# A change to a kernel

A Trainium2 kernel in Tile for eight cores. Each change is traced through the code before it is run; then its result is given, and at the end why.

## The inputs

From the reference program:

~~~python
kernel_name = 'mk_audio_tower_d1_tok_audfeat1024_r4_675259'
~~~

The reference program's inputs, by name, type and shape, before any split over the cores:

~~~text
x: bfloat16 [8, 750, 256]
L0_tok_W: bfloat16 [256, 768]
L0_tok_b: bfloat16 [256]
L0_attn_Wk: bfloat16 [256, 256]
L0_attn_Wq: bfloat16 [256, 256]
L0_attn_Wv: bfloat16 [256, 256]
L0_attn_Wp: bfloat16 [256, 256]
L0_attn_bp: bfloat16 [256]
L0_ffn_w1: bfloat16 [4, 256, 1024]
L0_ffn_b1: bfloat16 [4, 1024]
L0_ffn_w2: bfloat16 [4, 1024, 256]
L0_ffn_b2: bfloat16 [4, 256]
L0_ffn_wr: bfloat16 [256, 4]
L0_ffn_br: bfloat16 [4]
~~~

## The kernel

This version passes the check below.

~~~python
import numpy as np
import ml_dtypes
import concourse.bass as bass
import concourse.tile as tile
from concourse import mybir
from concourse.libnrt import PhysicalAddress, get_dma_mask_from_physical, logical_to_physical_core_id
BF = mybir.dt.bfloat16
F32 = mybir.dt.float32
ACT = mybir.ActivationFunctionType
ALU = mybir.AluOpType
AX = mybir.AxisListType
ENG = mybir.EngineType
T = 744
TS = [128, 128, 128, 128, 128, 104]
Q0 = [0, 384]
QN = [384, 360]
EXP_SET = "natural_log_exp_and_others"
GELU_SET = "gelu_and_others"
def input_shard_spec():
    return {"x": (("core_a", "core_b", "hbm"), None, None)}
def _consts():
    ident = np.eye(128, dtype=np.float32)
    mix = np.zeros((3, 128, 128), np.float32)
    onesp = np.zeros((3, 128, 128), np.float32)
    for k in range(3):
        for a in range(4):
            for b in range(4):
                if a != b:
                    mix[k, 32 * a, 32 * b + k] = 1.0
        for b in range(4):
            onesp[k, 0:4, 32 * b + k] = 1.0
    row0 = np.zeros((128, 128), np.float32)
    row0[0, :] = 1.0
    return np.concatenate([ident, row0, *mix, *onesp], axis=1).astype(ml_dtypes.bfloat16)
def _cf():
    p = np.arange(128)
    even = ((p % 32) < 16).astype(np.float32)
    tri = np.zeros((4, 4), np.float32)
    for e in range(4):
        for j in range(e):
            tri[e, j] = 1.0
    eps = np.full((128, 1), 1e-5, np.float32)
    hm = (p[:, None] // 16 == np.arange(8)[None, :]).astype(np.float32)
    return np.concatenate(
        [even[:, None], 1 - even[:, None], np.tile(tri.reshape(1, 16), (128, 1)), eps, hm], axis=1
    ).astype(np.float32)
def kernel(tc, ins, outs):
    nc = tc.nc
    out = outs[0]
    x = ins["x"]
    V, S, G, PE = nc.vector, nc.scalar, nc.gpsimd, nc.tensor
    cdram = nc.inline_tensor(_consts(), name="kconst_bf")
    cfdram = nc.inline_tensor(_cf(), name="kconst_f")
    with (
        tc.sbuf_pool(name="per", bufs=1) as per,
        tc.sbuf_pool(name="work", bufs=2) as work,
        tc.sbuf_pool(name="pp", bufs=3) as pp,
        tc.psum_pool(name="psS", bufs=2) as psS,
        tc.psum_pool(name="psO", bufs=1) as psO,
        tc.psum_pool(name="psM", bufs=1) as psM,
        tc.psum_pool(name="psF", bufs=2) as psF,
    ):
        cb = per.tile([128, 8, 128], BF, name="cb")
        cf = per.tile([128, 27], F32, name="cf")
        xs = per.tile([128, 6, 256], BF, name="xs")
        tw = per.tile([128, 2, 768], BF, name="tw")
        aw = per.tile([128, 4, 2, 256], BF, name="aw")
        w1 = [per.tile([128, 2, 1024], BF, name=f"w1_{e}") for e in range(4)]
        w2 = [per.tile([128, 8, 256], BF, name=f"w2_{e}") for e in range(4)]
        b1r = per.tile([32, 128], BF, name="b1r")
        b2r = per.tile([4, 256], BF, name="b2r")
        wr = per.tile([128, 2, 4], BF, name="wr")
        bb = per.tile([128, 2, 256], BF, name="bb")
        brb = per.tile([128, 4], BF, name="brb")
        xT = [per.tile([128, 2, 512], BF, name="xTa"), per.tile([128, 2, 384], BF, name="xTb")]
        twT = per.tile([128, 6, 256], BF, name="twT")
        awT = [per.tile([128, 2, 256], BF, name=f"awT{i}") for i in range(4)]
        h = [per.tile([128, 256], F32, name=f"h{i}") for i in range(6)]
        h2 = [per.tile([128, 256], F32, name=f"hr{i}") for i in range(6)]
        lgs = [per.tile([128, 3, 4], F32, name=f"lgs{i}") for i in range(2)]
        sels = [per.tile([128, 3, 4], F32, name=f"sels{i}") for i in range(2)]
        anchor = [per.tile([128, 1], F32, name=f"anc{i}") for i in range(2)]
        hn = [per.tile([128, 3, 256], BF, name=f"hn{i}") for i in range(2)]
        hnT = [per.tile([128, 2, 384], BF, name=f"hnT{i}") for i in range(2)]
        qT = [per.tile([128, 2, 384], BF, name=f"qT{i}") for i in range(2)]
        kT = [per.tile([128, 2, 2, 384], BF, name=f"kT{i}") for i in range(2)]
        v1 = [per.tile([128, 3, 16, 17], BF, name=f"v1_{i}") for i in range(2)]
        b1c = per.tile([128, 32], F32, name="b1c")
        gpad = per.tile([128, 32], BF, name="gpad")
        cg = per.tile([128, 256], BF, name="cg")
        dmat = per.tile([128, 3, 256], BF, name="dmat")
        y = [per.tile([128, 3, 256], BF, name=f"y{i}") for i in range(2)]
        yT = [per.tile([128, 2, 384], BF, name=f"yT{i}") for i in range(2)]
        xnT = [per.tile([128, 2, 384], BF, name=f"xnT{i}") for i in range(2)]
        gt = [per.tile([128, 3, 4], F32, name=f"gt{i}") for i in range(2)]
        gp = [per.tile([128, 4, 32], BF, name=f"gp{i}") for i in range(2)]
        ot = [per.tile([128, 3, 256], BF, name=f"ot{i}") for i in range(2)]
        hT = [[per.tile([128, 8, 384], BF, name=f"hT{e}")] for e in range(4)]
        rcs = [per.tile([128, 2, 3, 8, 1], F32, name=f"rc{i}") for i in range(2)]
        flag = [per.tile([1, 1], mybir.dt.int32, name=f"flag{i}") for i in range(2)]
        every = per.tile([128, 8, 6, 256], BF, name="every")
        warm = per.tile([128, 512], BF, name="warm")
        V.memset(warm[:], 0.0)
        nc.sync.dma_start(xs[:, 0:2, :], x[0, 0:256, :].rearrange("(t p) d -> p t d", p=128))
        nc.scalar.dma_start(cb[:, 0:2, :], cdram[:, 0:256].rearrange("p (k c) -> p k c", c=128))
        nc.sync.dma_start(xs[:, 2:4, :], x[0, 256:512, :].rearrange("(t p) d -> p t d", p=128))
        nc.scalar.dma_start(tw[:], ins["L0_tok_W"][:, :].rearrange("(c p) d -> p c d", p=128))
        for i, n in ((0, "Wq"), (1, "Wk"), (2, "Wv"), (3, "Wp")):
            nc.sync.dma_start(aw[:, i, :, :], ins["L0_attn_" + n][:, :].rearrange("(c p) d -> p c d", p=128))
        V.memset(bb[:], 0.0)
        G.dma_start(cf[:], cfdram[:, :])
        nc.sync.dma_start(bb[0:1, 0, :], ins["L0_tok_b"][:].unsqueeze(0))
        nc.sync.dma_start(xs[:, 4, :], x[0, 512:640, :])
        nc.sync.dma_start(xs[0:110, 5, :], x[0, 640:750, :])
        nc.sync.dma_start(bb[0:1, 1, :], ins["L0_attn_bp"][:].unsqueeze(0))
        nc.sync.dma_start(b1r[:], ins["L0_ffn_b1"][:, :].rearrange("e (m p) -> (e m) p", p=128))
        nc.sync.dma_start(wr[:], ins["L0_ffn_wr"][:, :].rearrange("(c p) e -> p c e", p=128))
        nc.sync.dma_start(brb[:], ins["L0_ffn_br"][:].unsqueeze(0).broadcast_to([128, 4]))
        for e in range(4):
            nc.sync.dma_start(w1[e][:], ins["L0_ffn_w1"][e, :, :].rearrange("(c p) h -> p c h", p=128))
        nc.sync.dma_start(b2r[:], ins["L0_ffn_b2"][:, :])
        nc.sync.dma_start(cb[:, 2:8, :], cdram[:, 256:1024].rearrange("p (k c) -> p k c", c=128))
        for e in range(4):
            nc.sync.dma_start(w2[e][:], ins["L0_ffn_w2"][e, :, :].rearrange("(m p) d -> p m d", p=128))
        ident = cb[:, 0, :]
        row0 = cb[:, 1, :]
        onesc = per.tile([128, 1], BF, name="onesc")
        V.memset(onesc[:], 1.0)
        V.memset(v1[0][:, :, :, 16:17], 1.0)
        V.memset(v1[1][:, :, :, 16:17], 1.0)
        G.memset(cg[:], 0.0)
        G.memset(gp[0][:], 0.0)
        G.memset(gp[1][:], 0.0)
        G.memset(ot[1][:, 2, :], 0.0)
        V.memset(rcs[0][:], 1.0)
        V.memset(rcs[1][:], 1.0)
        man = tc.manual_schedule(engines={ENG.Activation})
        man.__enter__()
        S.preload_act_table_set(EXP_SET)
        def big(dt=F32, n=512):
            return psS.tile([128, 2, n], dt, name="S", tag="S")
        def misc(shape, dt=F32):
            return psM.tile(shape, dt, name="m", tag="m")
        def fbank(shape, dt=F32):
            return psF.tile(shape, dt, name="f", tag="f")
        def xpose_x(g):
            tl = range(0, 4) if g == 0 else range(4, 6)
            p = big(BF, 1024) if g == 0 else misc([128, 2, 256], BF)
            for c in range(2):
                for k, i in enumerate(tl):
                    n = 128 if i < 5 else 110
                    PE.transpose(p[:, c, k * 128:k * 128 + n], xs[0:n, i, c * 128:(c + 1) * 128], ident[0:n, 0:n])
            w = 512 if g == 0 else 238
            if g == 0:
                V.tensor_copy(xT[0][:, 0, :], p[:, 0, 0:w])
                S.copy(xT[0][:, 1, :], p[:, 1, 0:w])
            else:
                V.tensor_copy(xT[1][:, :, 0:128], xT[0][:, :, 384:512])
                V.tensor_copy(xT[1][:, :, 128:128 + w], p[:, :, 0:w])
        def xpose_tw():
            p = big(BF, 1024)
            for o in range(2):
                for k in range(6):
                    PE.transpose(p[:, o, k * 128:(k + 1) * 128], tw[:, o, k * 128:(k + 1) * 128], ident)
            V.tensor_copy(twT[:, :, 0:128], p[:, 0, 0:768].rearrange("p (k o) -> p k o", k=6))
            S.copy(twT[:, :, 128:256], p[:, 1, 0:768].rearrange("p (k o) -> p k o", k=6))
        def xpose_aw(w0, e0, e1):
            p = big(BF, 1024)
            for m in range(2):
                for o in range(2):
                    for c in range(2):
                        PE.transpose(p[:, m, (c * 2 + o) * 128:(c * 2 + o + 1) * 128], aw[:, w0 + m, o, c * 128:(c + 1) * 128], ident)
            for m, e in ((0, e0), (1, e1)):
                dst, src = awT[w0 + m][:].rearrange("p c q -> p (c q)"), p[:, m, 0:512]
                if e == "v":
                    V.tensor_copy(dst, src)
                else:
                    S.copy(dst, src)
        def conv(hf, w):
            st = work.tile([128, 3, 6], F32, name="st")
            mv = work.tile([128, 3, 2], F32, name="mv")
            rs = work.tile([128, 3], F32, name="rs")
            if hf == 1:
                V.memset(mv[:], 1.0)
            for k in range(3):
                n = TS[3 * hf + k]
                hk = h[3 * hf + k]
                p = fbank([128, 256])
                pk = p[0:n, :]
                PE.matmul(pk, row0[:, 0:n], bb[:, 0, :], start=True, stop=False)
                for j in range(3):
                    for c in range(2):
                        t0 = k * 128 + 3 * j
                        PE.matmul(pk, xT[hf][:, c, t0:t0 + n], twT[:, j * 2 + c, :], start=False, stop=(j == 2 and c == 1))
                V.bn_stats(st[0:n, k, :], pk)
                if hf == 0:
                    S.copy(hk[0:n, :], pk)
                else:
                    V.tensor_copy(hk[0:n, :], pk)
                V.bn_aggr(mv[0:n, k, :], st[0:n, k, :])
            S.activation(rs[:], mv[:, :, 1], ACT.Ln, bias=cf[:, 18:19])
            S.activation(rs[:], rs[:], ACT.Exp, scale=-0.5)
            for k in range(3):
                n = TS[3 * hf + k]
                V.tensor_scalar(hn[hf][0:n, k, :], h[3 * hf + k][0:n, :], mv[0:n, k, 0:1], rs[0:n, k:k + 1], op0=ALU.subtract, op1=ALU.mult)
        def xpose(dst, src, hf, psum):
            for c in range(2):
                for k in range(3):
                    n = TS[3 * hf + k]
                    PE.transpose(psum[:, c, k * 128:k * 128 + n], src[0:n, k, c * 128:(c + 1) * 128], ident[0:n, 0:n])
            V.tensor_copy(dst[:, :, 0:QN[hf]], psum[:, :, 0:QN[hf]])
        def qk(hf, hg):
            n = QN[hf]
            for w in range(2):
                p = fbank([128, 384])
                for c in range(2):
                    PE.matmul(p[:, 0:n], awT[w][:, c, hg * 128:(hg + 1) * 128], hnT[hf][:, c, 0:n], start=(c == 0), stop=(c == 1))
                if w == 0:
                    if hf == 0 and hg == 0:
                        S.copy(qT[hf][:, hg, 0:n], p[:, 0:n])
                    else:
                        V.tensor_copy(qT[hf][:, hg, 0:n], p[:, 0:n])
                else:
                    V.tensor_scalar(kT[hf][:, hg, 0, 0:n], p[:, 0:n], cf[:, 0:1], None, op0=ALU.mult)
                    if True:
                        V.tensor_scalar(kT[hf][:, hg, 1, 0:n], p[:, 0:n], cf[:, 1:2], None, op0=ALU.mult)
        def vproj(hf):
            for k in range(3):
                n = TS[3 * hf + k]
                p = fbank([128, 256])
                for c in range(2):
                    PE.matmul(p[0:n, :], hnT[hf][:, c, k * 128:k * 128 + n], awT[2][:, c, :], start=(c == 0), stop=(c == 1))
                V.tensor_copy(v1[hf][0:n, k, :, 0:16], p[0:n, :].rearrange("p (h d) -> p h d", h=16))
        UNITS = [
            [[(0, 0, 384)], [(1, 128, 256), (2, 256, 128)]],
            [[(0, 0, 360)], [(1, 0, 360)], [(2, 0, 360)], [(3, 0, 360)], [(4, 128, 232), (5, 256, 104)]],
        ]
        po_t = {}
        def unit_qk(hf, hg, pr, u):
            par, s0 = pr // 2, 2 * (pr % 2)
            st = big()
            for a in range(2):
                off = 0
                for (kt, qo, n) in UNITS[hf][u]:
                    sp, kn = 32 * (s0 + a), TS[kt]
                    PE.matmul(
                        st[0:kn, a, off:off + n],
                        kT[kt // 3][sp:sp + 32, hg, par, (kt % 3) * 128:(kt % 3) * 128 + kn],
                        qT[hf][sp:sp + 32, hg, qo:qo + n],
                        start=True, stop=True, tile_position=(sp, 0), skip_group_check=True,
                    )
                    off += n
            return st
        def unit_exp(hf, u, st, P):
            off = 0
            for (kt, qo, n) in UNITS[hf][u]:
                kn = TS[kt]
                S.activation(P[0:kn, :, kt, qo:qo + n], st[0:kn, :, off:off + n], ACT.Exp, scale=0.25)
                off += n
                if kt >= 3 * hf:
                    G.affine_select(
                        P[0:kn, :, kt, qo:qo + kn], P[0:kn, :, kt, qo:qo + kn],
                        pattern=[[0, 2], [1, kn]], compare_op=ALU.is_ge, fill=0.0, base=0, channel_multiplier=-1,
                    )
        def av(hf, hg, pr, P, a):
            par, s0 = pr // 2, 2 * (pr % 2)
            if (hf, hg) not in po_t:
                po_t[hf, hg] = psO.tile([128, 3, 136], F32, name="po", tag="po")
            po = po_t[hf, hg]
            hl = 2 * (s0 + a) + par
            for qt in range(3):
                g = hf * 3 + qt
                n = TS[g]
                for kt in range(g + 1):
                    kn = TS[kt]
                    PE.matmul(
                        po[0:n, qt, hl * 17:hl * 17 + 17],
                        P[0:kn, a, kt, qt * 128:qt * 128 + n],
                        v1[kt // 3][0:kn, kt % 3, hg * 8 + hl, :],
                        start=(kt == 0), stop=(kt == g), skip_group_check=True,
                    )
        def norm(hf, hg):
            po = po_t[hf, hg]
            pv = po[:].rearrange("p t (h d) -> p t h d", d=17)
            rc = rcs[hf][:, hg]
            for (a, b, n) in ([(0, 3, 128)] if hf == 0 else [(0, 2, 128), (2, 3, 104)]):
                V.reciprocal(rc[0:n, a:b], pv[0:n, a:b, :, 16:17])
                V.tensor_tensor(
                    y[hf][0:n, a:b, hg * 128:(hg + 1) * 128].rearrange("p t (h d) -> p t h d", d=16),
                    pv[0:n, a:b, :, 0:16], rc[0:n, a:b].broadcast_to([n, b - a, 8, 16]), op=ALU.mult)
        def check(hf):
            r = rcs[hf][:].rearrange("p a b c d -> p (a b c d)")
            mm = work.tile([128, 2], F32, name="mm")
            ok = work.tile([128, 2], F32, name="ok")
            bad = work.tile([128, 1], BF, name="bad")
            V.tensor_reduce(mm[:, 0:1], r, axis=AX.X, op=ALU.max)
            V.tensor_reduce(mm[:, 1:2], r, axis=AX.X, op=ALU.min)
            V.tensor_scalar(ok[:, 0:1], mm[:, 0:1], 1e20, None, op0=ALU.is_le)
            V.tensor_scalar(ok[:, 1:2], mm[:, 1:2], 1e-30, ok[:, 0:1], op0=ALU.is_ge, op1=ALU.mult)
            V.tensor_scalar(bad[:], ok[:, 1:2], -1.0, 1.0, op0=ALU.mult, op1=ALU.add)
            pf = misc([1, 1])
            PE.matmul(pf[:], bad[:], onesc[:], start=True, stop=True)
            V.tensor_copy(flag[hf][:], pf[:])
        def safe_attention(hf):
            wk = [min(384, T - 384 * b) for b in range(hf + 1)]
            with tc.For_i(0, 8, 1) as hl:
                for hg in range(2):
                    qm = work.tile([128, 384], BF, name="qm")
                    V.tensor_scalar(qm[:, 0:QN[hf]], qT[hf][:, hg, 0:QN[hf]], cf[:, bass.ds(hl + 19, 1)], None, op0=ALU.mult)
                    for qt in range(3):
                        g = 3 * hf + qt
                        n = TS[g]
                        st = big()
                        for b in range(hf + 1):
                            w = min(wk[b], 128 * (g + 1) - 384 * b)
                            for par in range(2):
                                PE.matmul(st[0:n, b, 0:w], qm[:, qt * 128:qt * 128 + n], kT[b][:, hg, par, 0:w],
                                          start=(par == 0), stop=(par == 1))
                        nk = min(T, 128 * (g + 1))
                        sc = work.tile([128, 768], F32, name="sc")
                        for b in range(hf + 1):
                            w = min(wk[b], nk - 384 * b)
                            V.tensor_copy(sc[0:n, 384 * b:384 * b + w], st[0:n, b, 0:w])
                        G.affine_select(sc[0:n, 128 * g:128 * g + n], sc[0:n, 128 * g:128 * g + n], pattern=[[-1, n]],
                                        compare_op=ALU.is_ge, fill=-3e38, base=0, channel_multiplier=1)
                        mx = work.tile([128, 1], F32, name="mx")
                        V.tensor_reduce(mx[0:n], sc[0:n, 0:nk], axis=AX.X, op=ALU.max)
                        V.tensor_scalar(sc[0:n, 0:nk], sc[0:n, 0:nk], mx[0:n], None, op0=ALU.subtract)
                        pq = work.tile([128, 768], BF, name="pq")
                        S.activation(pq[0:n, 0:nk], sc[0:n, 0:nk], ACT.Exp, scale=0.25)
                        pt = psS.tile([128, 8, 128], BF, name="S", tag="S")
                        for kt in range(g + 1):
                            kn = TS[kt]
                            PE.transpose(pt[0:kn, kt, 0:n], pq[0:n, 128 * kt:128 * kt + kn], ident[0:n, 0:n])
                        ptb = work.tile([128, 6, 128], BF, name="ptb")
                        if g == 5:
                            V.tensor_copy(ptb[:, 0:5, 0:n], pt[:, 0:5, 0:n])
                            V.tensor_copy(ptb[0:104, 5, 0:n], pt[0:104, 5, 0:n])
                        else:
                            V.tensor_copy(ptb[:, 0:g + 1, 0:n], pt[:, 0:g + 1, 0:n])
                        po = psO.tile([128, 17], F32, name="po", tag="po")
                        for kt in range(g + 1):
                            kn = TS[kt]
                            PE.matmul(po[0:n, :], ptb[0:kn, kt, 0:n], v1[kt // 3][0:kn, kt % 3, bass.ds(hl + 8 * hg, 1), :].rearrange("p h d -> p (h d)"), start=(kt == 0), stop=(kt == g))
                        rq = work.tile([128, 1], F32, name="rq")
                        V.reciprocal(rq[0:n], po[0:n, 16:17])
                        V.tensor_scalar(y[hf][0:n, qt, bass.ds(hl * 16 + 128 * hg, 16)], po[0:n, 0:16], rq[0:n], None, op0=ALU.mult)
        def guard(hf):
            nonlocal man
            man.__exit__(None, None, None)
            rv = nc.values_load(flag[hf][:], min_val=0, max_val=128)
            with tc.If(rv != 0, preferred_fallthrough_block=False):
                safe_attention(hf)
                for c in range(2):
                    y_xpose(hf, c)
                mv, rs = proj(hf)
                xn = ln2(hf, mv, rs)
                xn_xpose(hf, xn)
            man = tc.manual_schedule(engines={ENG.Activation})
            man.__enter__()
            S.copy(anchor[hf][:], xnT[hf][:, 0, 0:1])
        def y_xpose(hf, c):
            pt = misc([128, 384], BF)
            for k in range(3):
                n = TS[3 * hf + k]
                PE.transpose(pt[:, k * 128:k * 128 + n], y[hf][0:n, k, c * 128:(c + 1) * 128], ident[0:n, 0:n])
            V.tensor_copy(yT[hf][:, c, 0:QN[hf]], pt[:, 0:QN[hf]])
        def proj(hf):
            st = work.tile([128, 3, 6], F32, name="st")
            mv = work.tile([128, 3, 2], F32, name="mv")
            rs = work.tile([128, 3], F32, name="rs")
            if hf == 1:
                V.memset(mv[:], 1.0)
            pb = psO.tile([128, 2, 256], F32, name="po", tag="po") if hf == 1 else None
            for k in range(3):
                i = 3 * hf + k
                n = TS[i]
                p = pb[0:n, k, :] if hf == 1 and k < 2 else fbank([128, 256])[0:n, :]
                PE.matmul(p, row0[:, 0:n], bb[:, 1, :], start=True, stop=False, skip_group_check=True)
                for c in range(2):
                    PE.matmul(p, yT[hf][:, c, k * 128:k * 128 + n], awT[3][:, c, :], start=False, stop=(c == 1), skip_group_check=True)
                V.tensor_tensor(h2[i][0:n, :], p, h[i][0:n, :], op=ALU.add)
                V.bn_stats(st[0:n, k, :], h2[i][0:n, :])
                V.bn_aggr(mv[0:n, k, :], st[0:n, k, :])
            return mv, rs
        def ln2(hf, mv, rs):
            S.activation(rs[:], mv[:, :, 1], ACT.Ln, bias=cf[:, 18:19])
            S.activation(rs[:], rs[:], ACT.Exp, scale=-0.5)
            xn = work.tile([128, 3, 256], BF, name="xn")
            for k in range(3):
                i = 3 * hf + k
                n = TS[i]
                V.tensor_scalar(xn[0:n, k, :], h2[i][0:n, :], mv[0:n, k, 0:1], rs[0:n, k:k + 1], op0=ALU.subtract, op1=ALU.mult)
            return xn
        def xn_xpose(hf, xn):
            pt = misc([128, 2, 384], BF)
            xpose(xnT[hf], xn, hf, pt)
        def router(hf):
            lg, sel = lgs[hf], sels[hf]
            if hf == 1:
                V.memset(lg[:], 0.0)
            pl = misc([128, 3, 4])
            for k in range(3):
                n = TS[3 * hf + k]
                for c in range(2):
                    PE.matmul(pl[0:n, k, :], xnT[hf][:, c, k * 128:k * 128 + n], wr[:, c, :], start=(c == 0), stop=(c == 1))
            for (a, b, n) in ([(0, 3, 128)] if hf == 0 else [(0, 2, 128), (2, 3, 104)]):
                V.tensor_tensor(lg[0:n, a:b, :], pl[0:n, a:b, :], brb[0:n].unsqueeze(1).broadcast_to([n, b - a, 4]), op=ALU.add)
            cmp = work.tile([128, 3, 4, 4], F32, name="cmp")
            eq = work.tile([128, 3, 4, 4], F32, name="eq")
            sm = work.tile([128, 3, 1], F32, name="sm")
            sl_ = work.tile([128, 3, 4], F32, name="sl_")
            lj = lg[:].unsqueeze(2).broadcast_to([128, 3, 4, 4])
            le = lg[:].unsqueeze(3).broadcast_to([128, 3, 4, 4])
            tri = cf[:, 2:18].rearrange("p (a b) -> p a b", a=4).unsqueeze(1).broadcast_to([128, 3, 4, 4])
            V.tensor_tensor(cmp[:], lj, le, op=ALU.is_gt)
            V.tensor_tensor(eq[:], lj, le, op=ALU.is_equal)
            V.tensor_tensor(eq[:], eq[:], tri, op=ALU.mult)
            V.tensor_tensor(cmp[:], cmp[:], eq[:], op=ALU.add)
            V.tensor_reduce(sel[:], cmp[:], axis=AX.X, op=ALU.add)
            V.tensor_scalar(sel[:], sel[:], 1.5, None, op0=ALU.is_lt)
            V.tensor_tensor(sl_[:], sel[:], lg[:], op=ALU.mult)
            V.tensor_reduce(sm[:], sl_[:], axis=AX.X, op=ALU.add)
            V.scalar_tensor_tensor(lg[:], lg[:], 2.0, sm[:].broadcast_to([128, 3, 4]), op0=ALU.mult, op1=ALU.subtract)
        def gates(hf):
            sel = sels[hf]
            th = work.tile([128, 3, 4], F32, name="th")
            S.activation(th[:], lgs[hf][:], ACT.Tanh, scale=0.5)
            V.tensor_scalar(th[:], th[:], 0.5, 0.5, op0=ALU.mult, op1=ALU.add)
            V.tensor_tensor(gt[hf][:], th[:], sel[:], op=ALU.mult)
            V.tensor_copy(gp[hf][:, :, 0:3], gt[hf][:].rearrange("p t e -> p e t"))
        def base(hf):
            p = misc([128, 128], BF)
            PE.transpose(p[:], gp[hf][:].rearrange("p a b -> p (a b)"), ident)
            gT = work.tile([128, 128], BF, name="gT")
            V.tensor_copy(gT[:], p[:])
            for k in range(3):
                n = TS[3 * hf + k]
                p2 = misc([128, 256])
                PE.matmul(p2[:], gT[:], dmat[:, k, :], start=True, stop=True)
                V.tensor_tensor(h2[3 * hf + k][0:n, :], p2[0:n, :], h2[3 * hf + k][0:n, :], op=ALU.add)
        def expert_consts():
            pc = misc([128, 256])
            for e in range(4):
                for m in range(8):
                    PE.matmul(pc[32 * e:32 * e + 1, :], gpad[:, e * 8 + m:e * 8 + m + 1], w2[e][:, m, :], start=(m == 0), stop=(m == 7), tile_position=(0, 32 * e))
            for e in range(4):
                V.tensor_copy(cg[32 * e:32 * e + 1, :], pc[32 * e:32 * e + 1, :])
            for k in range(3):
                pd = misc([128, 256])
                PE.matmul(pd[:], cb[:, 2 + k, :], cg[:], start=True, stop=False)
                PE.matmul(pd[:], cb[0:4, 5 + k, :], b2r[:], start=False, stop=True)
                V.tensor_copy(dmat[:, k, :], pd[:])
        def b1prep():
            pb = misc([128, 32], BF)
            PE.transpose(pb[:], b1r[:], ident[0:32, 0:32])
            V.tensor_copy(b1c[:], pb[:])
        def ffn1(hf, e, mp):
            qn = QN[hf]
            p = big()
            for a in range(2):
                m = 2 * mp + a
                for c in range(2):
                    PE.matmul(p[:, a, 0:qn], w1[e][:, c, m * 128:(m + 1) * 128], xnT[hf][:, c, 0:qn], start=(c == 0), stop=(c == 1))
            for a in range(2):
                m = 2 * mp + a
                S.activation(hT[e][0][:, m, 0:qn], p[:, a, 0:qn], ACT.Gelu, bias=b1c[:, e * 8 + m:e * 8 + m + 1])
        def ffn2(hf, e, k, alt=False):
            i = 3 * hf + k
            n = TS[i]
            p = fbank([128, 256])
            for m in range(8):
                PE.matmul(p[0:n, :], hT[e][0][:, m, k * 128:k * 128 + n], w2[e][:, m, :], start=(m == 0), stop=(m == 7))
            o = h2[i][0:n, :] if e < 3 else ot[hf][0:n, k, :]
            V.scalar_tensor_tensor(o, p[0:n, :], gt[hf][0:n, k, e:e + 1], h2[i][0:n, :], op0=ALU.mult, op1=ALU.add)
        pw = fbank([128, 512])
        for _ in range(9):
            PE.matmul(pw[:], warm[:, 0:128], warm[:], start=True, stop=True)
        xpose_x(0)
        xpose_tw()
        xpose_aw(0, "v", "s")
        conv(0, None)
        xpose_aw(2, "s", "s")
        xpose(hnT[0], hn[0], 0, misc([128, 2, 384], BF))
        qk(0, 0)
        fillers = []
        def fill(n=1):
            for _ in range(n):
                if fillers:
                    fillers.pop(0)()
        pend = []
        def flush(n=99):
            for _ in range(n):
                if pend:
                    pend.pop(0)()
        def attn_block(hf, hg, d, nfill):
            prs = (2 * d, 2 * d + 1)
            nkt = 3 * hf + 3
            nu = len(UNITS[hf])
            Ps = [pp.tile([128, 2, nkt, 384], BF, name="P", tag="P") for _ in prs]
            for u in range(nu):
                sts = [unit_qk(hf, hg, pr, u) for pr in prs]
                for st, P in zip(sts, Ps):
                    unit_exp(hf, u, st, P)
                flush(-(-len(pend) // (nu - u)))
                fill(nfill)
            for pr, P in zip(prs, Ps):
                for a in range(2):
                    pend.append(lambda hf=hf, hg=hg, pr=pr, P=P, a=a: av(hf, hg, pr, P, a))
            if d == 1:
                pend.append(lambda hf=hf, hg=hg: norm(hf, hg))
        fillers += [lambda: (vproj(0), qk(0, 1)), lambda: (xpose_x(1), conv(1, None)),
                    lambda: (xpose(hnT[1], hn[1], 1, misc([128, 2, 384], BF)), qk(1, 0)),
                    lambda: vproj(1), lambda: (qk(1, 1), b1prep())]
        for hg in range(2):
            for d in range(2):
                attn_block(0, hg, d, 1)
        pend += [lambda: y_xpose(0, 1), lambda: check(0)]
        fill(99)
        y_xpose(0, 0)
        st = {}
        def f_proj(hf):
            st["mv"] = proj(hf)
        def f_ln2(hf):
            st["xn"] = ln2(hf, *st["mv"])
            xn_xpose(hf, st["xn"])
        fillers += [lambda: None, lambda: None, lambda: None, lambda: f_proj(0), lambda: None, lambda: f_ln2(0)]
        attn_block(1, 0, 0, 1)
        attn_block(1, 0, 1, 1)
        fill(99)
        guard(0)
        S.preload_act_table_set(GELU_SET)
        S.activation(gpad[:], b1c[:], ACT.Gelu)
        for mp in range(4):
            ffn1(0, 0, mp)
        router(0)
        gates(0)
        for e in range(1, 3):
            for mp in range(4):
                ffn1(0, e, mp)
            if e == 1:
                expert_consts()
                base(0)
        S.preload_act_table_set(EXP_SET)
        fillers += [lambda e=e, k=k: ffn2(0, e, k) for e in range(3) for k in range(3)]
        attn_block(1, 1, 0, 1)
        y_xpose(1, 0)
        attn_block(1, 1, 1, 1)
        flush()
        y_xpose(1, 1)
        check(1)
        f_proj(1)
        S.preload_act_table_set(GELU_SET)
        for mp in range(4):
            ffn1(0, 3, mp)
        fill(99)
        S.preload_act_table_set(EXP_SET)
        f_ln2(1)
        for k in range(3):
            ffn2(0, 3, k)
        guard(1)
        S.preload_act_table_set(GELU_SET)
        for mp in range(4):
            ffn1(1, 0, mp)
        router(1)
        gates(1)
        base(1)
        for e in range(1, 4):
            for mp in range(4):
                ffn1(1, e, mp)
                if mp < 3:
                    ffn2(1, e - 1, mp)
        for k in range(3):
            ffn2(1, 3, k)
        man.__exit__(None, None, None)
        parts = [(0, 0, 3), (1, 0, 1), (1, 1, 2), (1, 2, 3)]
        def root_of(arm):
            base = arm.logical - arm.logical % 8
            return logical_to_physical_core_id(base, arm.node_id_4, trn_type="TRN2")
        with tc.collective(replica_groups=[list(range(8))], shared_outs=[every[:]], sems=len(parts)) as cc:
            for arm in tc.SwitchCoreId([ENG.Pool, ENG.SP], n=512):
                rank = arm.logical % 8
                dst = root_of(arm)
                if rank != 0:
                    pa = PhysicalAddress.from_phys(dst, node_id=arm.node_id_4)
                    mask = get_dma_mask_from_physical(arm.pa.phys, dst)
                    for i, (hf, a, b) in enumerate(parts):
                        cc.remote_dma(
                            every[:, rank, 3 * hf + a:3 * hf + b, :].rearrange("p t d -> p (t d)"),
                            ot[hf][:, a:b, :].rearrange("p t d -> p (t d)"),
                            remote_sem=cc.sems[i], pid=pa.pnc, routing_id=pa.rid, dma_engine_mask=mask)
                else:
                    cc.wait_entry_barrier(synchronizes=[every[:]])
                    total = sum(
                        get_dma_mask_from_physical(
                            logical_to_physical_core_id(arm.logical + r, arm.node_id_4, trn_type="TRN2"), dst).bit_count()
                        for r in range(1, 8))
                    for i, (hf, a, b) in enumerate(parts):
                        for t in range(a, b):
                            g = 3 * hf + t
                            n = TS[g]
                            nc.sync.dma_start(out[0, g * 128:g * 128 + n, :], ot[hf][0:n, t, :])
                        cc.wait_inc(cc.sems[i], total, acquire=[every[:, 1:8, 3 * hf + a:3 * hf + b, :]])
                        for t in range(a, b):
                            g = 3 * hf + t
                            n = TS[g]
                            nc.sync.dma_start(out[1:8, g * 128:g * 128 + n, :].rearrange("r p d -> p r d"), every[0:n, 1:8, g, :])
~~~

## The check

Each version is built for the chip and then run in the instruction-level simulator with its race detector on. The run must end, and the outputs must be finite and agree with the reference within bounds. A version can fail by a data race, a semaphore race, a deadlock, NaN or inf, wrong values, a read of memory that it has not written, or a refusal by the build. The simulator fills memory that was never written with NaN and refuses most reads of bytes that still belong to an earlier tile. Tile gives a tile its slot at its first write; tiles of one tag take their slots in the order in which the code first writes them, while other ready work may be reordered; a deadlock over slots is found when the kernel is built.

## Change 1, to the kernel above

~~~diff
--- before.py
+++ after.py
@@ -176,28 +176,31 @@
                     V.tensor_copy(dst, src)
                 else:
                     S.copy(dst, src)
-        def conv(hf, w):
-            st = work.tile([128, 3, 6], F32, name="st")
-            mv = work.tile([128, 3, 2], F32, name="mv")
+        lnw = {}
+        def conv_tile(hf, k):
+            if k == 0:
+                lnw[hf] = (work.tile([128, 3, 6], F32, name="st"), work.tile([128, 3, 2], F32, name="mv"))
+                if hf == 1:
+                    V.memset(lnw[hf][1][:], 1.0)
+            st, mv = lnw[hf]
+            n = TS[3 * hf + k]
+            hk = h[3 * hf + k]
+            p = fbank([128, 256])
+            pk = p[0:n, :]
+            PE.matmul(pk, row0[:, 0:n], bb[:, 0, :], start=True, stop=False)
+            for j in range(3):
+                for c in range(2):
+                    t0 = k * 128 + 3 * j
+                    PE.matmul(pk, xT[hf][:, c, t0:t0 + n], twT[:, j * 2 + c, :], start=False, stop=(j == 2 and c == 1))
+            V.bn_stats(st[0:n, k, :], pk)
+            if hf == 0:
+                S.copy(hk[0:n, :], pk)
+            else:
+                V.tensor_copy(hk[0:n, :], pk)
+            V.bn_aggr(mv[0:n, k, :], st[0:n, k, :])
+        def ln1(hf):
+            mv = lnw[hf][1]
             rs = work.tile([128, 3], F32, name="rs")
-            if hf == 1:
-                V.memset(mv[:], 1.0)
-            for k in range(3):
-                n = TS[3 * hf + k]
-                hk = h[3 * hf + k]
-                p = fbank([128, 256])
-                pk = p[0:n, :]
-                PE.matmul(pk, row0[:, 0:n], bb[:, 0, :], start=True, stop=False)
-                for j in range(3):
-                    for c in range(2):
-                        t0 = k * 128 + 3 * j
-                        PE.matmul(pk, xT[hf][:, c, t0:t0 + n], twT[:, j * 2 + c, :], start=False, stop=(j == 2 and c == 1))
-                V.bn_stats(st[0:n, k, :], pk)
-                if hf == 0:
-                    S.copy(hk[0:n, :], pk)
-                else:
-                    V.tensor_copy(hk[0:n, :], pk)
-                V.bn_aggr(mv[0:n, k, :], st[0:n, k, :])
             S.activation(rs[:], mv[:, :, 1], ACT.Ln, bias=cf[:, 18:19])
             S.activation(rs[:], rs[:], ACT.Exp, scale=-0.5)
             for k in range(3):
@@ -220,10 +223,14 @@
                         S.copy(qT[hf][:, hg, 0:n], p[:, 0:n])
                     else:
                         V.tensor_copy(qT[hf][:, hg, 0:n], p[:, 0:n])
+                elif hf == 0 and hg == 0:
+                    for par in range(2):
+                        V.tensor_scalar(kT[hf][:, hg, par, 0:n], p[:, 0:n], cf[:, par:par + 1], None, op0=ALU.mult)
                 else:
-                    V.tensor_scalar(kT[hf][:, hg, 0, 0:n], p[:, 0:n], cf[:, 0:1], None, op0=ALU.mult)
-                    if True:
-                        V.tensor_scalar(kT[hf][:, hg, 1, 0:n], p[:, 0:n], cf[:, 1:2], None, op0=ALU.mult)
+                    kk = work.tile([128, 384], BF, name="kk")
+                    V.tensor_copy(kk[:, 0:n], p[:, 0:n])
+                    for par in range(2):
+                        G.tensor_scalar(kT[hf][:, hg, par, 0:n], kk[:, 0:n], cf[:, par:par + 1], None, op0=ALU.mult)
         def vproj(hf):
             for k in range(3):
                 n = TS[3 * hf + k]
@@ -479,7 +486,9 @@
         xpose_x(0)
         xpose_tw()
         xpose_aw(0, "v", "s")
-        conv(0, None)
+        for k in range(3):
+            conv_tile(0, k)
+        ln1(0)
         xpose_aw(2, "s", "s")
         xpose(hnT[0], hn[0], 0, misc([128, 2, 384], BF))
         qk(0, 0)
@@ -494,6 +503,9 @@
                 if pend:
                     pend.pop(0)()
         def attn_block(hf, hg, d, nfill):
+            for _ in attn_units(hf, hg, d, nfill):
+                pass
+        def attn_units(hf, hg, d, nfill):
             prs = (2 * d, 2 * d + 1)
             nkt = 3 * hf + 3
             nu = len(UNITS[hf])
@@ -504,14 +516,15 @@
                     unit_exp(hf, u, st, P)
                 flush(-(-len(pend) // (nu - u)))
                 fill(nfill)
+                yield u
             for pr, P in zip(prs, Ps):
                 for a in range(2):
                     pend.append(lambda hf=hf, hg=hg, pr=pr, P=P, a=a: av(hf, hg, pr, P, a))
             if d == 1:
                 pend.append(lambda hf=hf, hg=hg: norm(hf, hg))
-        fillers += [lambda: (vproj(0), qk(0, 1)), lambda: (xpose_x(1), conv(1, None)),
-                    lambda: (xpose(hnT[1], hn[1], 1, misc([128, 2, 384], BF)), qk(1, 0)),
-                    lambda: vproj(1), lambda: (qk(1, 1), b1prep())]
+        fillers += [lambda: vproj(0), lambda: (qk(0, 1), xpose_x(1)), lambda: conv_tile(1, 0), lambda: conv_tile(1, 1),
+                    lambda: conv_tile(1, 2), lambda: (ln1(1), xpose(hnT[1], hn[1], 1, misc([128, 2, 384], BF))),
+                    lambda: qk(1, 0), lambda: vproj(1)]
         for hg in range(2):
             for d in range(2):
                 attn_block(0, hg, d, 1)
@@ -524,10 +537,11 @@
         def f_ln2(hf):
             st["xn"] = ln2(hf, *st["mv"])
             xn_xpose(hf, st["xn"])
-        fillers += [lambda: None, lambda: None, lambda: None, lambda: f_proj(0), lambda: None, lambda: f_ln2(0)]
+        fillers += [lambda: qk(1, 1), lambda: b1prep(), lambda: f_proj(0), lambda: None, lambda: None, lambda: f_ln2(0)]
         attn_block(1, 0, 0, 1)
-        attn_block(1, 0, 1, 1)
-        fill(99)
+        rest = attn_units(1, 0, 1, 1)
+        for _ in range(3):
+            next(rest)
         guard(0)
         S.preload_act_table_set(GELU_SET)
         S.activation(gpad[:], b1c[:], ACT.Gelu)
@@ -542,6 +556,8 @@
                 expert_consts()
                 base(0)
         S.preload_act_table_set(EXP_SET)
+        for _ in rest:
+            pass
         fillers += [lambda e=e, k=k: ffn2(0, e, k) for e in range(3) for k in range(3)]
         attn_block(1, 1, 0, 1)
         y_xpose(1, 0)
~~~

### Trace

1. The hunks, in order.
 - `conv` becomes `conv_tile(hf, k)` plus `ln1(hf)`. Work tags `st`, `mv`, `rs` are touched, with `lnw[hf]` carrying the tiles; psF tag `f`, `h`, `hn`.
 - `qk`: except for (0,0), the K half goes PSUM to a new work tile `kk` [128,384] BF by VectorE, then two `G.tensor_scalar` into `kT`.
 - The call `conv(0, None)` becomes three `conv_tile` calls and `ln1(0)`.
 - `attn_block` wraps a generator `attn_units`, which yields after each unit's flush and fill.
 - The first filler list grows from five entries to eight.
 - The second filler list starts `qk(1, 1)`, `b1prep()`, `f_proj(0)`. Block (1,0,1) runs three units before `guard(0)`; `fill(99)` there is gone.
 - The rest of the block runs after the second `S.preload_act_table_set(EXP_SET)`. It touches tags `S`, `P`, `po`.

2. `conv_tile`/`ln1`. For hf = 1 at k = 0 the tiles are made and `V.memset(lnw[hf][1][:], 1.0)` fills all of `mv` before `bn_aggr` overwrites rows. k = 2 has n = 104, so rows 104–127 keep 1.0 for the full-height `Ln`. For hf = 0 all n are 128. Between `conv_tile(1, 0)` and `ln1(1)` no other code makes an `st` or `mv` tile; `proj(0)` comes later. With bufs = 2, this closes at `mv = lnw[hf][1]`.

3. `kk`. Is GpSimd given PSUM? The Trainium skill (PSUM) states that GpSimd cannot touch PSUM. Here VectorE's `V.tensor_copy(kk[:, 0:n], p[:, 0:n])` evacuates, and `G.tensor_scalar` reads `kk` and `cf`, both SBUF, and writes `kT` in SBUF. The masks in `cf` are 0 or 1, so rounding to bf16 before the mask gives the same values. Columns 0:n with n = 384 or 360 are written before they are read. Growth is 768 bytes times two buffers. Closed.

4. First filler list. Blocks (0,·,·) have two units each, four blocks, so eight fills for eight fillers.
 - Fill 1 is `vproj(0)`, before the first flush of an `av` in block (0,0,1).
 - Fill 2 is `qk(0, 1)` and `xpose_x(1)`, before block (0,1,0) and before `conv_tile(1, 0)` at fill 3.
 - Fills 4 to 8 are conv tiles 1 and 2, `ln1(1)` with the transposes, `qk(1, 0)`, `vproj(1)`.
 All of hf = 1, hg = 0 is present before `attn_block(1, 0, 0, 1)`. Closed.

5. Second filler list against `pend`. On entry to block (1,0,0), `pend` holds four `av(0,1,…)`, `norm(0,1)`, `y_xpose(0,1)`, `check(0)`: seven. With nu = 5, `flush(-(-len(pend) // (nu - u)))` gives:
 - u = 0: ceil(7/5) = 2 (two `av`); fill runs `qk(1,1)`.
 - u = 1: ceil(5/4) = 2 (two `av`); fill runs `b1prep()`.
 - u = 2: ceil(3/3) = 1 (`norm(0,1)`); fill runs `f_proj(0)`.
 - u = 3: ceil(2/2) = 1 (`y_xpose(0,1)`).
 - u = 4: 1 (`check(0)`).
 Does `f_proj(0)` meet a written `yT[0]`? `proj` reads `yT[hf][:, c, k * 128:k * 128 + n]` for c = 0 and 1. Only c = 0 was written, by `y_xpose(0, 0)` before the block; c = 1 is written one unit later. In the old list three `None` entries put `f_proj(0)` at u = 3, after that unit's flush. So the new order reads bytes of `yT[0][:, 1, :]` that nothing has written. The code order makes the later write follow the read, so no scheduling cures it. This is a true fault if the kernel reaches the simulator.

6. `guard(0)` in the middle of block (1,0,1). After block (1,0,0), `pend` has four `av(1,0,…)`. The rest generator flushes ceil(4/5) = 1, ceil(3/4) = 1, ceil(2/3) = 1 over u = 0, 1, 2. The first of them creates and writes `po_t[1, 0]` with tag `po`, in a pool with bufs = 1. At the guard one `av` of block (1,0,0) is left, and four `av` of block (1,0,1) and `norm(1,0)` are not yet appended. So the only `po` slot is open.
 The `If` body runs `safe_attention(0)`, which makes `po = psO.tile([128, 17], F32, name="po", tag="po")`. It needs the slot. It cannot go first, since `po_t[1, 0]` is written earlier in the code.

7. Is an open `po` at the guard harmless, as it was before the change? Before, the whole of block (1,0,1)'s exps preceded the guard; only PE `av` matmuls and VectorE `norm(1,0)` followed it. None of those touches anything the `If` writes: they use `P`, `v1`, `po`, `rcs[1]`, `y[1]`. As ready work they can be moved ahead of the `If`, which frees the slot. That escape must be tested for the new code.

8. The new code leaves u = 3 and u = 4 after the guard. The last `av` matmuls read `P[0:kn, a, kt, …]` for kt = 3, 4, 5. Key tile 3 is u = 3, tiles 4 and 5 are u = 4. So `norm(1,0)` depends on those exps.
 - On Activation, `man = tc.manual_schedule(engines={ENG.Activation})` is re-entered after the `If`, and its first instruction is `S.copy(anchor[hf][:], xnT[hf][:, 0, 0:1])`, reading what the `If` writes. The u = 3 exps come later in that fixed order, after all the Gelu work of `ffn1(0, 0..2, …)`.
 - Independently, u = 3's `st = big()` is a tile of tag `S`, and the `If` body writes tiles of tag `S` (`st = big()` and `pt` in `safe_attention`). Tiles of one tag are first written in code order, so u = 3's scores cannot be written before the `If`.

9. The chain: the `If` waits for the `po` slot; the slot is released only after `norm(1,0)`; `norm(1,0)` waits for the last `av` matmuls; those wait for exps u = 3 and 4; those wait for `anchor` and for `S` tiles later than the `If`. This closes on itself. The `If` is one scheduling unit, so its inner tiles cannot be spread out. Whether the branch would be taken at run time does not matter, because slots are given at build. The cycle holds on every schedule.

10. Remaining places. `P` has three buffers: block (1,0,1) holds two, and block (1,1,0) takes more later, freed by `av` flushes in code order; the `If` body makes no `P`. `guard(1)` comes after `flush()` and `f_proj(1)`, so no attention accumulator is open there. `f_ln2(0)` runs at the rest's u = 0, before `guard(0)`, so removing `fill(99)` leaves no filler behind.

11. Weighing. Two faults stand: the slot cycle over the single `po` buffer around `guard(0)`, and the early read of `yT[0][:, 1, :]` by `proj(0)`. The cycle is met while Tile schedules, before any instruction is simulated; the read would show only in the simulator. The forecast is a deadlock found by the build.

Verdict before the run: it deadlocks (chance of passing: 2 in 100).

### Result

The version deadlocked.

~~~text
concourse.bass_interp.DeadlockException: Deadlock detected!
Tile po_922 (needed by I-890, BassTileConditionalBlock from kernel.py::359) is waiting for a slot of tag 'po' (without tag= or offset=, a tile's tag is its name) of pool 'psO' (bufs=1); all of that tag's slots are held by po_799.
If the tiles on a line above must be live at the same time, raise bufs= for their tag or give some of them another tag.
Core 0, ins I-1101, InstTensorCopy from kernel.py::368 deadlocked waiting for instruction I-1098, InstTensorCopy from kernel.py::214 to complete in instruction I-1101
Core 0, ins I-1102, InstLoadActFuncSet from kernel.py::546 deadlocked waiting for instruction I-1101, InstTensorCopy from kernel.py::368 to start in instruction I-1102
Core 0, ins I-1103, InstActivation from kernel.py::547 deadlocked waiting for instruction I-1102, InstLoadActFuncSet from kernel.py::546 to start in instruction I-1103
Core 0, ins I-1105, InstMatmult from kernel.py::471 deadlocked waiting for instruction I-1098, InstTensorCopy from kernel.py::214 to complete in instruction I-1105
Core 0, ins I-1105, InstMatmult from kernel.py::471 deadlocked waiting for instruction I-1039, InstMatmult from kernel.py::341 to start in instruction I-1105
Core 0, ins I-1106, InstMatmult from kernel.py::471 deadlocked waiting for instruction I-1098, InstTensorCopy from kernel.py::214 to complete in instruction I-1106
Core 0, ins I-1106, InstMatmult from kernel.py::471 deadlocked waiting for instruction I-1105, InstMatmult from kernel.py::471 to start in instruction I-1106
Core 0, ins I-1106, InstMatmult from kernel.py::471 deadlocked waiting for instruction I-1039, InstMatmult from kernel.py::341 to start in instruction I-1106
Core 0, ins I-1107, InstMatmult from kernel.py::471 deadlocked waiting for instru
~~~

## Trying a fix

Steps 6 to 9 found this: `po_922` is the conditional block's tile in `safe_attention(0)`, and `po_799`, the only buffer of tag `po`, is the open `po_t[1, 0]`. The fallback needs another bank, such as tag `m`'s. Step 5's early `f_proj(0)` must also follow `y_xpose(0, 1)`.

~~~diff
--- before.py
+++ after.py
@@ -346,5 +346,5 @@
                         else:
                             V.tensor_copy(ptb[:, 0:g + 1, 0:n], pt[:, 0:g + 1, 0:n])
-                        po = psO.tile([128, 17], F32, name="po", tag="po")
+                        po = misc([128, 17])
                         for kt in range(g + 1):
                             kn = TS[kt]
@@ -538,5 +538,5 @@
             st["xn"] = ln2(hf, *st["mv"])
             xn_xpose(hf, st["xn"])
-        fillers += [lambda: qk(1, 1), lambda: b1prep(), lambda: f_proj(0), lambda: None, lambda: None, lambda: f_ln2(0)]
+        fillers += [lambda: qk(1, 1), lambda: b1prep(), lambda: None, lambda: f_proj(0), lambda: None, lambda: f_ln2(0)]
         attn_block(1, 0, 0, 1)
         rest = attn_units(1, 0, 1, 1)
~~~

`safe_attention(0)` no longer asks for the held slot. Tag `m` has no tile open across `guard(0)`, and 68 bytes fit its existing bank, so PSUM stays at eight banks. `f_proj(0)` now runs at u = 3, after `y_xpose(0, 1)`, and `f_ln2(0)` still precedes the guard. The remaining risk is another wait hidden by the first deadlock, around the split block; its `P` and `S` counts close, so a pass is likely. Chance of passing: 86 in 100.

The patched version passed the check.

The run confirms that the slot wait is gone and that the patched version passes the simulated check; it was not run on a chip. The `po = misc([128, 17])` hunk cures the build fault, leaving units 3 and 4 behind `guard(0)`. The fallback now shares the single `m` buffer, and `f_proj(0)` runs one unit later. No run tested either hunk alone, so neither is proven separately.

## Why change 1 failed

The deciding rules are `bufs=1` and the fixed Activation order in the code, with the check's statement that tiles of one tag are first written in code order. The `safe_attention` line also stands in the kernel before the change. There all exps of block (1,0,1) preceded the guard, so the remaining `av` calls and `norm(1,0)` could move ahead of the `If`. The second fault's rule is the check's: a version can fail by a read of memory that it has not written.

On a chip. The build stops while the instructions are being ordered, so no program exists and nothing reaches a chip.

The trace in hindsight. The deciding steps 6 to 9 hold, and the message confirms the slot wait between the conditional block and an open `po`.

The counts recompute: flushes 2, 2, 1, 1, 1 from seven entries in block (1,0,0), then 1, 1, 1 from four, one `av` left at the guard.

The second fault, in step 5, stands in the code, but no run showed it, since the build stopped first. The patched version lacks it: the flushes are unchanged, and `f_proj(0)` is now the fourth filler, so it runs at u = 3 after that unit's flush of `y_xpose(0,1)`.

To carry over. When a block is split around a conditional, list each tag the conditional body allocates and count the tiles of that tag still open there. If they leave the body too few buffers, check that enough of them can be finished without any instruction that must wait for the conditional; work that only stands behind it in the code may still be moved ahead. When fillers and pending work are reordered, recount the flushes per unit so that each producer is flushed before the filler that reads it.
